# A change to a kernel

A Trainium2 kernel in raw Bass. Each change is traced through the code before it is run; then its result is given, and at the end why.

## The kernel

This version passes the check below. Parts that the changes do not touch are left out, as marked.

~~~python
import math
from contextlib import ExitStack
import concourse.bass as bass
from concourse import mybir
P = 128
NB, L, D = 2, 1024, 256
NT, TB = NB * L // P, L // P
KD = D // P
BLK = 512
NBLK = NB * L // BLK
S2, DC = 77, 192
CC = DC // 2
H0, DH0 = 16, 16
HG = 8
GW = HG * S2
BW = GW // 2
NCH = 5
NE, HID0 = 8, 512
# ... lines 19 to 25 left out
NSEL = 2
ST = (NSEL * NB * L + NE * (P - 1)) // P
FLOOR = -0.5 + 1.0 / 512
# ... lines 29 to 33 left out
HG_BANK = ((2, 3, 4, 5), (2, 3, 0, 1))
S_ORDER = ((0, 0), (1, 0), (2, 1), (3, 1), (0, 1), (1, 1), (2, 0), (3, 0))
ARENA = 37144
SCAT = 4
# ... lines 38 to 43 stand in the diff
BF16 = mybir.dt.bfloat16
I32, U32 = mybir.dt.int32, mybir.dt.uint32
U8 = mybir.dt.uint8
ALU = mybir.AluOpType
ACT = mybir.ActivationFunctionType
AX = mybir.AxisListType.X
# ... lines 50 to 53 left out
    def done(self, ins):
        self.n += 1
        ins.then_inc(self.sem, 1)
    def settle(self):
        self.eng.wait_ge(self.sem, self.n)
def build(nc, d, out, last="F"):
    ctx = ExitStack()
    with ctx:
        def sb(name, shape, dt=F32):
            return ctx.enter_context(nc.sbuf_tensor(name, shape, dt))
        def sem(name):
            return ctx.enter_context(nc.semaphore(name))
        stages = "ABCDEF"[:"ABCDEF".index(last) + 1]
        ps = ctx.enter_context(nc.psum_tensor("ps", [P, 8, BLK], F32))
        X = sb("X", [P, NT, D])
# ... lines 69 to 74 stand in the diff
        ramps = sb("ramps", [P, 2, R])
        trir = sb("trir", [P, P])
        halfpi = sb("halfpi", [P, 1])
        wq0, wo0 = sb("wq0", [P, KD, D]), sb("wo0", [P, KD, D])
        wk0, wv0 = sb("wk0", [CC, 2, D]), sb("wv0", [CC, 2, D])
        bias0 = sb("bias0", [P, 3, KD])
        ctxT = sb("ctxT", [CC, 2, NB * S2])
        wg0, wof = sb("wg0", [P, KD, NE]), sb("wof", [P, 4, D])
        wq1, wk1, wv1 = sb("wq1", [P, D]), sb("wk1", [CC, 2, P]), sb("wv1", [CC, 2, D])
        b1 = sb("b1", [P, HID1 // P])
        gb_ffn = sb("gb_ffn", [P, 2, KD])
        wx = sb("wx", [P, KD, D + NE])
        rows = sb("rows", [P, 9, D])
        BO0, BOF, GNI, BNI, GNO, BNO, B2, DSKIP, BEXP = range(9)
        mgate = sb("mgate", [P, 1])
        b1p = sb("b1p", [P, HID1 // P])
        tmask8, vmask8 = sb("tmask8", [P, NT], U8), sb("vmask8", [P, NB, S2], U8)
        bstat = sb("bstat", [P, TB + 2, 6])
        mv = sb("mv", [P, 3 * TB, 2])
        rstd = sb("rstd", [P, 3 * TB])
        arena = sb("arena", [P, ARENA])
        class Region:
            def __init__(self, at=0):
                self.at = at
            def take(self, *dims):
                n = math.prod(dims)
                v = arena[:, self.at:self.at + n]
                self.at += n
                assert self.at <= ARENA, self.at
                names = "abcd"[:len(dims)]
                if len(dims) > 1:
                    kw = {c: k for c, k in zip(names, dims)}
                    v = v.rearrange(f"p ({' '.join(names)}) -> p {' '.join(names)}", **kw)
                return v
        ra = Region()
        kblk, vblk = ra.take(2, NB, GW), ra.take(2, NB, GW)
        vwo = ra.take(NB, 2 * NCH, D)
        zA, zTA, qT = ra.take(TB, D), ra.take(KD, L), ra.take(2, L)
        Pb, PT = ra.take(4, GW), ra.take(2, NCH * P)
        kvT = ra.take(2, 2, NB * S2)
        mxA, smA = ra.take(4, HG), ra.take(4, HG)
        w1all = Region(ARENA - KD * NE * 2 * HID0).take(KD, NE, 2 * HID0)
        assert ra.at <= ARENA - KD * NE * 2 * HID0
        rb = Region()
        rb.take(8 * KW * R)
        rkern = Region()
        Pr, Pi, Qr, Qi = (rkern.take(KW, R) for _ in range(4))
        tk = [rkern.take(KW * R) for _ in range(4)]
        assert rkern.at == rb.at
        KT = rb.take(R, NS)
        zB = Region(2 * NB * GW).take(NT, D)
        assert TB * D <= 2 * NB * GW and (2 * NB * GW + NT * D) <= rkern.at
        zTB = rb.take(2, KD, BLK)
        xg, xTg = rb.take(2, D), rb.take(2, KD, P)
        sig, gt, bof = rb.take(2, HID0), rb.take(2, HID0), rb.take(2, D)
        rt = [rb.take(NT, NE) for _ in range(12)]
        r1 = [rb.take(NT) for _ in range(8)]
        r8 = [rb.take(NE) for _ in range(6)]
        pos = rb.take(NSEL, NT)
# ... lines 134 to 148 stand in the diff
        onerow = sb("onerow", [1, P], BF16)
        iota, pcol = sb("iota", [P, P]), sb("pcol", [P, 1])
        rk = Region()
# ... lines 152 to 154 left out
        keep_k = rk.at
        kp = sb("kp", [P, 20, P])
# ... lines 157 to 161 left out
        rc = Region(keep_k)
        U, XIN = rc.take(NT, D), rc.take(NT, D)
        AT, VW = rc.take(NT * P), rc.take(NB, 2, 2 * D)
        keep_c = rc.at
        uT = rc.take(2, KD, P)
        wqk = rc.take(KD, NB, SW)
        filmS = Region(rc.at).take(2, 2 * D)
# ... lines 169 to 179 left out
        keep_kl = rc.at
        wfilm = Region(keep_kl).take(KD, 2, 2 * D)
        FX = Region(keep_kl).take(16, P)
        XS0 = Region(keep_kl + 2048).take(4, 2, 2, D)
        yg = [Region(at).take(NSEL, 4, HID0) for at in (0, keep_k + NT * D, keep_kl + 2048, 0)]
        G, GT = Region(keep_kl + 2048 + 4096).take(2, HID0), Region(keep_k + 12 * D).take(2, 4, P)
        SD = Region(keep_kl - (L // P) * D).take(2, 2, 2 * D)
        rd = Region(keep_c)
        YF0, FI = rd.take(4, 4, D), rd.take(16, P)
        assert rd.at <= keep_kl - (L // P) * D
        XS1 = Region(keep_k + NT * D).take(4, 2, 2, D)
        YF1 = Region(keep_kl + 2048).take(4, 4, D)
        Hs = Region(keep_kl + 2048 + 4096).take(2, BLK)
        re_ = Region(keep_kl - (L // P) * D)
        xnE, xT = re_.take(4, D), re_.take(KD, BLK)
        hT = Region(keep_c).take(HID1 // P, BLK)
        rw = Region(keep_k - 4 * L)
        w1, w2 = rw.take(KD, HID1), rw.take(HID1 // P, D)
        rf = Region(keep_k + NT * D)
        zF, zTF = rf.take(2, 4, D), rf.take(KD, BLK)
        rf = Region()
        yF = rf.take(NT, D)
        lg, oh, r16 = rf.take(NT, NE), rf.take(NT, NE), rf.take(6, NT)
        assert rf.at <= keep_k - 4 * L
        fs = Region(keep_kl).take(8, NT, NE)
        scr_z = nc.dram_tensor("scr_z", [NT * P, D], F32, kind="Internal").ap()
        scr_g = nc.dram_tensor("scr_g", [(NSEL * NT + ST) * P, HID0], F32, kind="Internal").ap()
        scr_k = nc.dram_tensor("scr_k", [L, D], F32, kind="Internal").ap()
        names = """x_in0 x_in1 consts_in wA_in wB_in wC_in wE_in rows_in kparam_in dft_in
# ... lines 209 to 216 stand in the diff
            top_neg top_full exC ex_sum weighted xn_ready film_sb attn_ready AT_ps AT_sb film_ps xin_ready maskC vw_zero bfilm_in
            dfx_in sd_ready xf_ps xf_sb yf_ready inv_ps hs_sb unfolded fo_ps xt_ready
            lnE_stats lnE_rstd zE_ready xTE_ps xTE_sb b1p_ps b1p_sb hE_ps hE_sb oE_ps oE_read
# ... lines 220 to 225 left out
        def prow(name):
            return d[name].rearrange("(o d) -> o d", o=1).broadcast_to([P, D])
# ... lines 228 to 235 left out
        def ln_stats(v, own, src, n, at, signal, bs=0):
# ... lines 237 to 239 left out
            for j in range(n):
                ins = v.bn_aggr(mv[:, at + j, :], bstat[:, bs + j, :])
            ins.then_inc(s[signal], 1)
        def ln_rstd(p, own, n, at, stats, count, signal):
            p.wait_ge(s[stats], count)
            own.done(p.tensor_scalar(rstd[:, at:at + n], mv[:, at:at + n, 1], EPS, None, ALU.add))
            own.settle()
            p.tensor_tensor(rstd[:, at:at + n], rstd[:, at:at + n], neghalf[:, 0:n], ALU.pow).then_inc(s[signal], 1)
# ... lines 248 to 255 left out
        def bank(i, n=BLK):
            return ps[:, i, 0:n]
        @block.sync
        def _(sp):
# ... lines 260 to 272 left out
            sp.wait_ge(s["b1_zero"], 1)
# ... lines 274 to 296 left out
            sp.wait_ge(s["b1r_ready"], 3)
# ... lines 298 to 304 left out
            if "B" in stages:
                for i in range(NBLK):
                    sp.wait_ge(s["zB_ready"], 4 * i + 4)
                    sp.dma_start(scr_z.rearrange("(t p) n -> p t n", p=P)[:, 4 * i:4 * i + 4, :], zB[:, 4 * i:4 * i + 4, :])\
                        .then_inc(s["z_out"], 16)
                stage_end("sync", sp)
            if "C" in stages:
                for i in range(2):
                    sp.wait_ge(s[f"gs{i}"], 16 * ((ST + 1 - i) // 2))
# ... lines 314 to 355 left out
        def _(pe):
            def mm(o, l, r, first, final):
                return pe.matmul(o, l, r, start=first, stop=final)
# ... lines 359 to 381 left out
            for b in range(NB):
# ... lines 383 to 408 left out
                for step in range(NU + 3):
                    if step < NU:
# ... lines 411 to 413 left out
                        for c in range(2):
                            ins = mm(ps[:, 2 * (u % 2) + c, 0:BW], qT[:, g, t * P:(t + 1) * P],
                                     kblk[:, g, b, c * BW:(c + 1) * BW], True, True)
                        ins.then_inc(s["scores_ready"], 1)
                    if 0 <= step - 2 < NU:
# ... lines 419 to 422 left out
                        for c in range(NCH):
                            m = min(P, GW - c * P)
                            ins = pe.transpose(ps[0:m, 4 + c // 4, (c % 4) * P:(c % 4) * P + P],
                                               Pb[:, u % 4, c * P:c * P + m], ident[:])
                        ins.then_inc(s["pt_ps"], 1)
                    if 0 <= step - 3 < NU:
# ... lines 429 to 433 left out
                        for c in range(NCH):
                            m = min(P, GW - c * P)
                            ins = mm(ps[:, 6 + T % 2, 0:D], PT[0:m, u % 2, c * P:(c + 1) * P], vwo[0:m, b, g * NCH + c, :],
                                     g == 0 and c == 0, g == 1 and c == NCH - 1)
                        ins.then_inc(s["oA_ps"], 1)
# ... lines 439 to 445 stand in the diff
                            if n >= 2:
                                pe.wait_ge(s["zTB_sb"], n - 1)
# ... lines 448 to 478 stand in the diff
                def turn_x(u):
                    pe.wait_ge(s[f"gx{u % 2}"], 16 * (u // 2 + 1))
                    if u >= 2:
                        pe.wait_ge(s["xTg_sb"], u - 1)
                    for k in range(KD):
                        ins = pe.transpose(ps[:, 5 + u % 2, k * P:(k + 1) * P],
                                           xg[:, u % 2, k * P:(k + 1) * P], ident[:])
# ... lines 486 to 488 left out
                for st in range(ST + 2):
                    if st < ST:
# ... lines 491 to 495 left out
                        for half in range(2):
                            cols = slice(half * HID0, (half + 1) * HID0)
                            o = bank(2 * (u % 2) + half)
                            mm(o, picked[:, u:u + 1].broadcast_to([BROWS, P]), b1r[:, cols], True, False)
                            for k in range(KD):
                                ins = mm(o, xTg[:, u % 2, k, :],
                                         w1all[:, k, bass.ds(e, 1), cols].rearrange("p o n -> p (o n)"), False, k == KD - 1)
                        ins.then_inc(s["h_ps"], 1)
                        if u + 2 < ST:
# ... lines 505 to 519 left out
            if "C" in stages:
# ... lines 521 to 578 left out
                for step in range(NT + 1):
# ... lines 580 to 583 left out
                    if step >= 1:
# ... lines 585 to 588 left out
                        pe.transpose(ps[0:S2, 4, 0:P], a77[:, n % 2, :], ident[:]).then_inc(s["AT_ps"], 1)
# ... lines 590 to 725 left out
            if "F" in stages:
# ... lines 727 to 730 left out
                ohf = oh.rearrange("p t e -> p (t e)")
# ... lines 732 to 734 left out
                mm(bank(5, NT * NE), ones[:], ohf, True, True).then_inc(s["cum_ps"], 1)
        @block.scalar
        def _(a):
            own = Steps(a, s["own_a"])
            def copy(o, i):
                return a.activation(o, i, ACT.Copy)
# ... lines 741 to 746 left out
            for b in range(NB):
# ... lines 748 to 752 left out
                for h in range(2):
                    for g in range(2):
                        n = (b * 2 + h) * 2 + g
                        a.wait_ge(s["qT_ps"], n + 1)
                        a.activation(qT[:, g, h * BLK:(h + 1) * BLK], bank(6 + n % 2), ACT.Identity,
                                     bias=bias0[:, 0, g:g + 1]).then_inc(s["qT_sb"], 1)
                if b == 0:
                    for vb in range(NB):
                        for g in range(2):
                            for c in range(NCH):
                                n, m = (vb * 2 + g) * NCH + c, min(P, GW - c * P)
                                a.wait_ge(s["vwo_ps"], n + 1)
                                copy(vwo[0:m, vb, g * NCH + c, :], ps[0:m, 4 + n % 4, 0:D]).then_inc(s["vwo_sb"], 1)
                NU = 2 * TB
                for step in range(NU + 2):
                    if step < NU:
                        u = b * NU + step
                        a.wait_ge(s["scores_read"], u + 1)
                        a.activation(Pb[:, u % 4, :], Pb[:, u % 4, :], ACT.Exp, scale=1.0 / math.sqrt(DH0))\
                            .then_inc(s["probs_exp"], 1)
                    if step >= 2:
# ... lines 774 to 777 left out
                        last_rows = GW - 4 * P
                        own.done(copy(PT[:, u % 2, 0:4 * P], bank(4)))
                        copy(PT[0:last_rows, u % 2, 4 * P:5 * P], ps[0:last_rows, 5, 0:P]).then_inc(s["pt_sb"], 1)
            stage_end("scalar", a)
# ... lines 782 to 803 stand in the diff
                        a.wait_ge(s["h_ps"], u - 1)
                    copy(xTg[:, u % 2, :, :].rearrange("p k c -> p (k c)"), ps[:, 5 + u % 2, 0:D])\
                        .then_inc(s["xTg_sb"], 1)
# ... lines 807 to 816 left out
                for st in range(ST + 2):
                    if st < ST:
# ... lines 819 to 822 left out
                        a.activation(sig[:, u % 2, :], bank(2 * (u % 2) + 1), ACT.Sigmoid).then_inc(s["sig_ready"], 1)
                        if u + 2 < ST:
# ... lines 825 to 839 left out
                    if 0 <= c < KCH and part == 3:
                        a.wait_ge(s["kv_arg"], 2 * c + 2)
                        for mag in (Pr, Qr):
                            a.activation(mag, mag, ACT.Exp).then_inc(s["mag_ready"], 1)
                stage_end("scalar", a)
            if "C" in stages:
                a.wait_ge(s["prepC_ps"], 1)
                copy(k1T[:, :], bank(0, NB * S2)).then_inc(s["prepC_sb"], 1)
                for g in range(2):
                    a.wait_ge(s["prepC_ps"], 2 + g)
                    copy(vT1[:, g, :], bank(1 + g, NB * S2)).then_inc(s["prepC_sb"], 1)
                for b in range(NB):
                    for g in range(2):
                        a.wait_ge(s["prepC_ps"], 4 + 2 * b + g)
                        copy(wqk[:, g, b, :], bank(4 + 2 * b + g, SW)).then_inc(s["prepC_sb"], 1)
                for T in range(NT):
# ... lines 856 to 858 left out
                    copy(GT[:, T % 2, :, :].rearrange("p f c -> p (f c)"), bank(4 + T % 2)).then_inc(s["sumT_sb"], 1)
                def put_uT(n):
# ... lines 861 to 863 left out
                    copy(uT[:, n % 2, :, :].rearrange("p k c -> p (k c)"), ps[:, n % 2, 0:D]).then_inc(s["uT_sb"], 1)
# ... lines 865 to 868 left out
                def put_spectrum(i):
                    a.wait_ge(s["xf_ps"], i + 1)
                    copy(XS0[:, i // 2, i % 2, :, :].rearrange("p j n -> p (j n)"), bank(5)).then_inc(s["xf_sb"], 1)
# ... lines 872 to 874 left out
                for n in range(NT + 1):
# ... lines 876 to 895 left out
                    if n:
# ... lines 897 to 900 left out
                        copy(AT[0:S2, T * P:(T + 1) * P], ps[0:S2, 4, 0:P]).then_inc(s["AT_sb"], 1)
                        if T < TB:
                            a.wait_ge(s["ks_ps"], T + 1)
                            copy((KS0r, KS0i)[T // 4][:, T % 4, :], ps[:, 5, 0:D]).then_inc(s["ks_sb"], 1)
# ... lines 905 to 909 left out
                        copy(filmS[:, T % 2, :], bank(6 + T % 2)).then_inc(s["film_sb"], 1)
                put_spectrum(7)
                stage_end("scalar", a)
            if "D" in stages:
                a.wait_ge(s["sd_ready"], 4)
                for i, (m, ri) in enumerate(S_ORDER):
                    a.wait_ge(s["xf_ps"], 8 + i + 1)
                    copy(XS1[:, m, ri, :, :].rearrange("p j n -> p (j n)"), bank(i % 4)).then_inc(s["xf_sb"], 1)
                def put_H(b):
                    for q in range(2):
# ... lines 920 to 922 left out
                        copy(Hs[:, q, :], bank(HG_BANK[b][2 * q])).then_inc(s["hs_sb"], 1)
                put_H(0)
            if "E" in stages:
# ... lines 926 to 940 left out
                for i in range(NBLK):
# ... lines 942 to 953 left out
                    if i + 1 < NBLK:
                        put_xT(i + 1)
            if "F" in stages:
                put_zTF(NBLK - 2)
                put_zTF(NBLK - 1)
                a.wait_ge(s["lgF"], 1)
                a.activation(fs[:, 1], fs[:, 0], ACT.Exp).then_inc(s["lgF_exp"], 1)
        @block.gpsimd
        def _(p):
# ... lines 963 to 965 left out
                p.wait_ge(s["xbE"], n + 1)
                p.tensor_tensor(X[:, n, :], X[:, n, :], oE[:, n % 2, :], ALU.add).then_inc(s["xE_done"], 1)
            p.memset(b1s[0], 0.0).then_inc(s["b1_zero"], 1)
# ... lines 969 to 974 stand in the diff
            def front_A(b):
                ln_rstd(p, own, TB, 0, "lnA_stats", b + 1, "lnA_rstd")
            def bias_A(T):
# ... lines 978 to 980 left out
            for b in range(NB):
                p.wait_ge(s["zA_ready"], (b + 1) * TB)
                for st in range(2 * TB):
                    if b == 0 and st == 8:
                        front_A(1)
                    if b == 1 and st == 8 and "B" in stages:
                        ln_rstd(p, own, TB, 0, "lnB_stats", 1, "lnB_rstd")
# ... lines 988 to 991 left out
                    pv = Pb[:, u % 4, :].rearrange("p (h k) -> p h k", h=HG)
                    p.tensor_tensor(pv, pv, smA[:, u % 4, :].unsqueeze(2).broadcast_to([P, HG, S2]), ALU.mult)\
                        .then_inc(s["probs_norm"], 1)
# ... lines 995 to 1008 stand in the diff
                    if st < ST:
                        if st >= 2:
                            p.wait_ge(s["xTg_ps"], st - 1)
                        p.indirect_dma_start(xg[:, st % 2, :], None, scr_z,
                                             bass.IndirectOffsetOnAxis(ap=idsU[:, st:st + 1], axis=0))\
                            .then_inc(s[f"gx{st % 2}"], 16)
                    if st >= SCAT:
                        u = st - SCAT
                        p.wait_ge(s["g_ready"], u + 1)
                        p.indirect_dma_start(scr_g, bass.IndirectOffsetOnAxis(ap=destU[:, u:u + 1], axis=0),
                                             gt[:, u % 2, :], None).then_inc(s[f"gs{u % 2}"], 16)
# ... lines 1020 to 1025 stand in the diff
                    c, part = (st - KOFF) // KPARTS, (st - KOFF) % KPARTS
                    if 0 <= c < KCH and part == 5:
                        p.wait_ge(s["kp_par"], 1)
                        if c:
                            p.wait_ge(s["k_ps"], 2 * c)
                        for i, dst in enumerate((Pr, Qr)):
                            p.tensor_tensor(dst.rearrange("p (j c) r -> p j c r", j=2), chan(6, c),
                                            ramps[:, i, :].unsqueeze(1).unsqueeze(1).broadcast_to([P, 2, 16, R]), ALU.mult)\
# ... lines 1034 to 1121 left out
        def _(v):
            own = Steps(v, s["own_v"])
            def tt(o, x, y, op):
                own.done(v.tensor_tensor(o, x, y, op))
            def ts(o, x, c1, c2, op0, op1=ALU.bypass):
                own.done(v.tensor_scalar(o, x, c1, c2, op0, op1) if c2 is not None else v.tensor_scalar(o, x, c1, None, op0))
            def stt(o, x, c, y, op0, op1):
                return v.scalar_tensor_tensor(out=o, in0=x, scalar=c, in1=y, op0=op0, op1=op1)
            def bc(x, n):
                return x.unsqueeze(2).broadcast_to([x.shape[0], x.shape[1], n])
            def earlier_tiles(a, b, totals):
                own.done(v.memset(a, 0.0))
                own.settle()
                own.done(v.tensor_copy(a[:, 1:NT, :], totals[:, 0:NT - 1, :]))
                own.settle()
                shift = 1
                while shift < NT:
                    own.done(v.tensor_copy(b[:, 0:shift, :], a[:, 0:shift, :]))
                    tt(b[:, shift:NT, :], a[:, shift:NT, :], a[:, 0:NT - shift, :], ALU.add)
                    own.settle()
                    a, b, shift = b, a, 2 * shift
                return a
# ... lines 1144 to 1165 left out
            def split_bias(i):
                v.wait_ge(s["b1_in"], 48)
# ... lines 1168 to 1171 left out
                v.tensor_copy(b1r[part, :], x[part, :]).then_inc(s["b1r_ready"], 1)
                v.wait_ge(s["b1r_ready"], i + 1)
                if i < 2:
                    tt(rest[part, :], x[part, :], b1r[part, :], ALU.subtract)
                    own.settle()
            def front_B(b):
                ln_stats(v, own, lambda j: X[:, b * TB + j, :], TB, TB * b, "lnB_stats")
                v.wait_ge(s["lnB_rstd"], b + 1)
                for t in range(TB):
                    n = b * TB + t
# ... lines 1182 to 1187 stand in the diff
                    for b in range(NB):
                        v.tensor_tensor((kblk, vblk)[i][:, g, b, :].rearrange("p (h k) -> p h k", h=HG),
                                        kvT[:, i, g, b * S2:(b + 1) * S2].unsqueeze(1).broadcast_to([P, HG, S2]),
                                        bc(mask16[:], S2), ALU.mult).then_inc(s["kblk_ready"], 1)
            for b in range(NB):
                NU = 2 * TB
                for step in range(NU + 4):
# ... lines 1195 to 1201 left out
                    elif "B" in stages:
                        norm_within(step, lambda j: X[:, j, :], lambda j: zB[:, j, :], "zB_ready",
                                    "lnB_stats", ("lnB_rstd", 1), ("vwo_ps", 4 * NCH))
                    if step < NU:
# ... lines 1206 to 1208 left out
                        own.done(v.tensor_reduce(mxA[:, u % 4, :].rearrange("p (c h) -> p c h", c=2), sv, AX, ALU.max))
# ... lines 1210 to 1212 left out
                        v.tensor_tensor(Pb[:, u % 4, :].rearrange("p (c h k) -> p c h k", c=2, h=4), sv,
                                        mxA[:, u % 4, :].rearrange("p (c h) -> p c h", c=2).unsqueeze(3)
                                        .broadcast_to([P, 2, 4, S2]), ALU.subtract).then_inc(s["scores_read"], 1)
                    if 1 <= step <= NU:
                        u = b * NU + step - 1
                        v.wait_ge(s["probs_exp"], u + 1)
                        own.done(v.tensor_reduce(smA[:, u % 4, :], Pb[:, u % 4, :].rearrange("p (h k) -> p h k", h=HG), AX, ALU.add))
# ... lines 1220 to 1223 left out
                        v.wait_ge(s["oA_ps"], 2 * T + 2)
                        v.wait_ge(s["xbA"], T + 1)
                        v.tensor_tensor(X[:, T, :], X[:, T, :], ps[:, 6 + T % 2, 0:D], ALU.add).then_inc(s["xA_done"], 1)
# ... lines 1227 to 1233 stand in the diff
                    own.done(v.tensor_reduce(o, x, AX, kind))
                    own.settle()
                def tts(o, x, y, kind):
                    tt(o, x, y, kind)
                    own.settle()
# ... lines 1239 to 1327 stand in the diff
                    own.settle()
                    tt(o, o, r, ALU.subtract)
                    own.settle()
                    return stt(r, o, -1.0, o, ALU.mult, ALU.max)
# ... lines 1332 to 1337 left out
                def op(o, x, y, kind):
                    tt(q(o), q(x), q(y), kind)
                    own.settle()
                def turns(o, r, x):
                    ts(r, x, ROUND, -ROUND, ALU.add, ALU.add)
                    own.settle()
                    tt(o, x, r, ALU.subtract)
                    own.settle()
                def coefficients():
# ... lines 1347 to 1350 left out
                    ts(q(13), q(13), 1 / (2 * math.pi), None, ALU.mult)
                    own.settle()
                    turns(q(TURN), q(14), q(13))
                    stt(q(ABS), q(TURN), -1.0, q(TURN), ALU.mult, ALU.max).then_inc(s["kp_par"], 1)
# ... lines 1355 to 1389 left out
                for st in range(ST + 2):
                    if st < ST:
# ... lines 1392 to 1395 left out
                        v.tensor_tensor(gt[:, u % 2, :], bank(2 * (u % 2)), sig[:, u % 2, :], ALU.mult).then_inc(s["g_ready"], 1)
# ... lines 1397 to 1429 left out
            if "C" in stages:
# ... lines 1431 to 1437 left out
                for b in range(NB):
                    v.tensor_tensor(kb1[:, b, :].rearrange("p (h k) -> p h k", h=H1),
                                    k1T[:, b * S2:(b + 1) * S2].unsqueeze(1).broadcast_to([P, H1, S2]),
                                    bc(mask32[:], S2), ALU.mult).then_inc(s["prepC_v"], 1)
# ... lines 1442 to 1463 left out
                def film_rows():
# ... lines 1465 to 1470 left out
                    for b in range(NB):
                        for io in range(2):
# ... lines 1473 to 1483 left out
                            v.nop().then_inc(s["prepC_v"], 1)
# ... lines 1485 to 1505 left out
                for step in range(NT + 1):
# ... lines 1507 to 1515 left out
                    for r in range(TOPK // 8):
                        if n < NT:
                            cur = S if r == 0 else Rr
                            before = own.n
                            for h in range(H1):
                                if r:
                                    v.wait_ge(own.sem, before - H1 + h + 1)
                                own.done(v.max(top[:, par, h, 8 * r:8 * r + 8], hv(cur)[:, h, :]))
                            for h in range(H1):
                                v.wait_ge(own.sem, before + h + 1)
# ... lines 1526 to 1530 left out
                    if n < NT:
                        v.nop().then_inc(s["top_full"], 1)
                    if 2 <= step <= 9:
                        m = step - 2
                        v.wait_ge(s["ks_sb"], m + 1)
                        v.tensor_tensor((KSCr, KSCi)[m // 4][:, m % 4, :], ps[:, 5, D:2 * D], (KS0r, KS0i)[m // 4][:, m % 4, :],
                                        (ALU.add, ALU.subtract)[m % 4 // 2]).then_inc(s["ks_done"], 1)
# ... lines 1538 to 1553 left out
            if "D" in stages:
# ... lines 1555 to 1595 left out
                def second_block_end(b, r):
# ... lines 1597 to 1604 left out
                    v.tensor_tensor(Z, Z, tmpD[:, 1], (ALU.subtract, ALU.add)[r]).then_inc(s["yf_ready"], 1)
# ... lines 1606 to 1719 left out
            if "F" in stages:
# ... lines 1721 to 1729 left out
                v.tensor_tensor(fs[:, 0], lg, bc(r16[:, 0, :], NE), ALU.subtract).then_inc(s["lgF"], 1)
# ... lines 1731 to 1736 left out
                v.tensor_tensor(oh, oh, bc(r16[:, 1, :], NE), ALU.is_equal).then_inc(s["oh_ready"], 1)
# ... lines 1738 to 1742 left out
                before = earlier_tiles(fs[:, 2], fs[:, 3], bank(5, NT * NE).rearrange("p (t e) -> p t e", e=NE))
# ... lines 1744 to 1751 left out
                for T in range(NT):
                    stt(X[:, T, :], yF[:, T, :], r16[:, 5, T:T + 1], X[:, T, :], ALU.mult, ALU.add).then_inc(s["xF_ready"], 1)
# ... lines 1754 to 1757 left out
def host_inputs(inp):
# ... lines 1759 to 1774 left out
    fwd = np.concatenate([np.cos(ang), -np.sin(ang)], 1)
    fwd[:, N // 2] = 1.0 - 2.0 * (np.arange(N // 2) % 2)
    o["c_dftf"] = fwd.astype(np.float32)
    def half_step(t, m, ri):
        freq = 4 * p[None, :].astype(np.int64) + FREQ[m]
        a = np.pi * (((2 * t[:, None].astype(np.int64) + 1) * freq) % (2 * N)) / N
        w = (np.cos(a), -np.sin(a))[ri]
# ... lines 1782 to 1785 left out
    o["c_dftx"] = np.concatenate([half_step(ts_[k], m, ri) for ri in range(2) for m in range(4) for k in range(2)], 1)\
        .astype(np.float32)
    weight = np.full((4, 2, P), 2.0 / N)
    weight[0, :, 0] /= 2
    o["c_dfti"] = np.concatenate([half_step(ts_[q], m, ri).T * weight[m, ri][:, None]
                                  for q in range(2) for m in range(4) for ri in range(2)], 1).astype(np.float32)
# ... lines 1792 to 1794 left out
    def columns(*v):
        return np.concatenate([x.reshape(-1, P) for x in v]).T
    o["bias0"] = columns(A["L0_xattn_bq"], bkv[:, 0].reshape(D), bkv[:, 1].reshape(D))
    o["ctxT"] = A["ctx_768"].reshape(NB * S2, DC).T
    o["wq0"], o["wo0"] = A["L0_xattn_Wq"].T, A["L0_xattn_Wo"].T
    o["wg0"], o["wof"] = A["L0_ffn_Wg"].T, A["L0_ffn_Wo"].T
    o["w1t"] = A["L0_ffn_W1"].transpose(0, 2, 1)
    o["b1e"] = A["L0_ffn_b1"]
# ... lines 1803 to 1809 stand in the diff
        o["L1_xattn_" + n] = A["L1_xattn_" + n]
    o["b_film"] = np.concatenate([A["L1_xattn_b_film_in"], A["L1_xattn_b_film_out"]])[None]
    o["L0_xattn_bo"], o["L0_ffn_bo"], o["L1_ffn_b_expert"] = A["L0_xattn_bo"], A["L0_ffn_bo"], A["L1_ffn_b_expert"]
    o["gb_ffn"] = columns(A["L1_xattn_g_ffn"], A["L1_xattn_b_ffn"])
    o["b1"] = columns(A["L1_xattn_b1"])
    o["wx"] = np.concatenate([A["L1_ffn_w_expert"], A["L1_ffn_w_gate"]], 1)
# ... lines 1816 to 1818 left out
    o["text_mask"] = mirrored(A["mask_BxS_bf1"]).view(np.uint8).reshape(NT, P).T
    o["vision_mask"] = A["mask_BxS2_bf1"].view(np.uint8)
    return {k: np.ascontiguousarray(x) for k, x in o.items()}
# ... lines 1822 to 1832 left out
~~~

## The check

Each version is built for the chip and then run in the instruction-level simulator with its race detector on. The run must end, and the outputs must be finite and agree with the reference within bounds. A version can fail by a data race, a semaphore race, a deadlock, NaN or inf, wrong values, a read of memory that it has not written, or a refusal by the build. The simulator fills memory that was never written with NaN and refuses most reads of bytes that still belong to an earlier tile.

## Change 1, to the kernel above

~~~diff
--- before.py
+++ after.py
@@ -38,6 +38,7 @@
 BROWS = 2 * 32 + NE
 HUGE = 1.0e30
 TAKEN = -3.0e38
+LOW_POOL = (3, 5, 7)
 ROUND = 1.5 * 2.0 ** 23
 EPS = 1e-5
 F32 = mybir.dt.float32
@@ -69,6 +70,7 @@
         ident = sb("ident", [P, P])
         ones = sb("ones", [P, P])
         tri = sb("tri", [P, P])
+        trib, onesb = sb("trib", [P, P], BF16), sb("onesb", [P, P], BF16)
         neghalf, negone = sb("neghalf", [P, 8]), sb("negone", [P, H1])
         mask16, mask32 = sb("mask16", [P, HG]), sb("mask32", [P, H1])
         desc8 = sb("desc8", [P, 4, NE])
@@ -134,15 +136,19 @@
         phi, plo = rb.take(NSEL, NT), rb.take(NSEL, NT)
         ends8, te = rb.take(ST, NE), rb.take(ST)
         idw = [rb.take(ST) for _ in range(4)]
-        hieq = rb.take(2, 4, ST)
+        oh2, both = rb.take(NSEL, NT, NE), rb.take(NSEL, NT, NE)
+        tri8, m88, idcol = rb.take(NE, NE), rb.take(NE, NE), rb.take(NSEL * NT)
+        ohb = rb.take(NT * NE // 2).bitcast(BF16).rearrange("p (t e) -> p t e", e=NE)
+        cnt8 = rb.take(NE)
+        hival = Region().take(NSEL * NT, ST)
+        low_at = [NSEL * NT * ST] + [rkern.at - BLK * (3 - i) for i in range(3)] + [rkern.at + BLK * i for i in range(4)]
+        lowhot = [Region(at).take(4, P) for at in low_at]
+        assert low_at[0] + BLK <= 2 * NB * GW and low_at[1] >= 2 * NB * GW + NT * D
         assert rb.at <= ARENA - KD * NE * 2 * HID0
         cw = sb("cw", [P, NSEL + 1, NT])
         idsU, destU = sb("idsU", [P, ST], U32), sb("destU", [P, ST], U32)
         slotid = sb("slotid", [P, ST])
         teI = sb("teI", [P, ST], I32)
-        lowhot = wq0[:].rearrange("p k n -> p (k n)").bitcast(BF16).rearrange("p (a b c) -> p a b c", a=2, b=4)
-        hihot = wo0[:].rearrange("p k n -> p (k n)").bitcast(BF16)[:, 0:16 * ST]\
-            .rearrange("p (a b c d) -> p a b c d", a=2, b=4, c=2)
         b1r = sb("b1r", [BROWS, 2 * HID0], BF16)
         picked = sb("picked", [BROWS, ST], BF16)
         erow = sb("erow", [BROWS, 1])
@@ -209,8 +215,8 @@
             own_v own_p own_a stage_end
             lnA_stats lnA_rstd zA_ready zTA_ps zTA_sb qT_ps qT_sb kv_ps kv_sb kblk_ready vwo_ps vwo_sb
             scores_ready scores_read probs_exp probs_sum probs_norm pt_ps pt_sb oA_ps xA_done xbA
-            lnB_stats lnB_rstd zB_ready zTB_ps zTB_sb lgT_ps lgT_sb lgB_ps lgB_exp0 lgB_exp ohB_ready cntB_ps
-            hieq_ready low_ready hi_ready table_ps route_ready w1all_in b1_zero b1_in b1r_ready z_out
+            lnB_stats lnB_rstd zB_ready zTB_ps zTB_sb lgT_ps lgB_step lgB_exp cntB_ps
+            pos_ready low_ready lowp_ready hi_ready cw_ready table_ps route_ready w1all_in b1_zero b1_in b1r_ready z_out
             gx0 gx1 xTg_ps xTg_sb h_ps sig_ready g_ready gs0 gs1 sum_ready sumT_ps sumT_sb oB_ps gy0 gy1 xB_done
             kp_exp kp_par kv_arg mag_ready k_trig k_sin k_used k_ps k_sb k_out k_in w2_in wfilm_in ks_ps ks_sb ks_done
             lnC_stats lnC_rstd u_ready uT_ps uT_sb lnU_rstd prepC_ps prepC_sb prepC_v sC_ps sC_read
@@ -439,7 +445,7 @@
             stage_end("tensor", pe)
             if "B" in stages:
                 pe.wait_ge(s["wB_in"], 64)
-                for i in range(NBLK + 2):
+                for i in range(NBLK + 1):
                     if i < NBLK:
                         for n in range(4 * i, 4 * i + 4):
                             pe.wait_ge(s["zB_ready"], n + 1)
@@ -448,31 +454,30 @@
                             for k in range(KD):
                                 ins = pe.transpose(ps[:, n % 2, k * P:(k + 1) * P], zB[:, n, k * P:(k + 1) * P], ident[:])
                             ins.then_inc(s["zTB_ps"], 1)
-                    if 1 <= i <= NBLK:
-                        pe.wait_ge(s["zTB_sb"], 4 * i)
-                        if i >= 2:
-                            pe.wait_ge(s["lgT_sb"], i - 1)
-                        for k in range(KD):
-                            ins = mm(ps[0:NE, 3, :], wg0[:, k, :], zTB[:, (i - 1) % 2, k, :], k == 0, k == KD - 1)
+                    if i:
+                        for n in range(4 * i - 4, 4 * i):
+                            pe.wait_ge(s["zTB_sb"], n + 1)
+                            for k in range(KD):
+                                ins = mm(ps[:, 2, n * NE:(n + 1) * NE], zTB[:, (i - 1) % 2, k, n % 4 * P:(n % 4 + 1) * P],
+                                         wg0[:, k, :], k == 0, k == KD - 1)
                         ins.then_inc(s["lgT_ps"], 1)
-                    if i >= 2:
-                        pe.wait_ge(s["lgT_sb"], i - 1)
-                        for t in range(4):
-                            n = 4 * (i - 2) + t
-                            ins = pe.transpose(ps[:, 2, n * NE:(n + 1) * NE], sig[0:NE, i % 2, t * P:(t + 1) * P],
-                                               ident[0:NE, 0:NE])
-                        ins.then_inc(s["lgB_ps"], 1)
-                pe.wait_ge(s["ohB_ready"], 1)
-                ohf = rt[7].rearrange("p t e -> p (t e)")
-                mm(bank(4, NT * NE), tri[:], ohf, True, True)
-                mm(bank(5, NT * NE), ones[:], ohf, True, True).then_inc(s["cntB_ps"], 1)
+                pe.wait_ge(s["lgB_step"], 2)
+                mm(bank(5, NE), ones[:], cnt8, True, True).then_inc(s["cntB_ps"], 1)
+                cum = bank(4, NT * NE).rearrange("p (t e) -> p t e", e=NE)
+                mm(cum, trib[:], ohb, True, False)
+                for t in range(NT - 1):
+                    ins = mm(cum[:, t + 1:NT, :], onesb[:], ohb[:, t:t + 1, :].broadcast_to([P, NT - 1 - t, NE]), False, t == NT - 2)
+                ins.then_inc(s["cntB_ps"], 1)
                 for i in range(NSEL * NT // 4):
-                    pe.wait_ge(s["low_ready"], i + 1)
                     pe.wait_ge(s["hi_ready"], i + 1)
+                    if i in LOW_POOL:
+                        pe.wait_ge(s["lowp_ready"], LOW_POOL.index(i) + 1)
+                    else:
+                        pe.wait_ge(s["low_ready"], i + 1 - sum(k < i for k in LOW_POOL))
                     for j in range(4):
-                        ins = mm(bank(6, 2 * ST), lowhot[:, i % 2, j, :], hihot[:, i % 2, j, :, :].rearrange("p a b -> p (a b)"),
+                        ins = mm(bank(6, ST), lowhot[i][:, j, :], hival[:, 4 * i + j, :],
                                  i + j == 0, i == NSEL * NT // 4 - 1 and j == 3)
-                    ins.then_inc(s["table_ps"], 1)
+                ins.then_inc(s["table_ps"], 1)
                 pe.wait_ge(s["route_ready"], 1)
                 pe.wait_ge(s["w1all_in"], 16 * NE)
                 pe.wait_ge(s["b1r_ready"], 3)
@@ -782,22 +787,16 @@
             if "B" in stages:
                 a.wait_ge(s["kparam_in"], 16 * 6)
                 a.activation(kp[:, 5, :], kp[:, 4, :], ACT.Exp).then_inc(s["kp_exp"], 1)
-                for i in range(NBLK + 1):
-                    if i < NBLK:
-                        for t in range(4):
-                            n = 4 * i + t
-                            a.wait_ge(s["zTB_ps"], n + 1)
-                            if i >= 2 and t == 0:
-                                a.wait_ge(s["lgT_ps"], i - 1)
-                            copy(zTB[:, i % 2, :, t * P:(t + 1) * P], ps[:, n % 2, 0:D].rearrange("p (k c) -> p k c", k=KD))\
-                                .then_inc(s["zTB_sb"], 1)
-                    if i >= 1:
-                        a.wait_ge(s["lgT_ps"], i)
-                        if i >= 3:
-                            a.wait_ge(s["lgB_ps"], i - 2)
-                        copy(sig[0:NE, (i - 1) % 2, :], ps[0:NE, 3, :]).then_inc(s["lgT_sb"], 1)
-                a.wait_ge(s["lgB_exp0"], 1)
+                for n in range(NT):
+                    i, t = n // 4, n % 4
+                    a.wait_ge(s["zTB_ps"], n + 1)
+                    if i >= 2 and t == 0:
+                        a.wait_ge(s["lgT_ps"], i - 1)
+                    copy(zTB[:, i % 2, :, t * P:(t + 1) * P], ps[:, n % 2, 0:D].rearrange("p (k c) -> p k c", k=KD))\
+                        .then_inc(s["zTB_sb"], 1)
+                a.wait_ge(s["lgB_step"], 3)
                 a.activation(rt[1], rt[0], ACT.Exp).then_inc(s["lgB_exp"], 1)
+                a.activation(r1[3], r1[2], ACT.Exp).then_inc(s["lgB_exp"], 1)
                 def put_x(u):
                     a.wait_ge(s["xTg_ps"], u + 1)
                     if u >= 2:
@@ -969,6 +968,7 @@
             own.done(p.memset(neghalf[:], -0.5))
             own.done(p.memset(negone[:], -1.0))
             own.done(p.memset(ones[:], 1.0))
+            own.done(p.memset(onesb[:], 1.0))
             own.done(p.memset(onerow[:], 1.0))
             own.done(p.memset(halfpi[:], math.pi / 2))
             own.settle()
@@ -995,14 +995,13 @@
             stage_end("gpsimd", p)
             if "B" in stages:
                 ln_rstd(p, own, TB, TB, "lnB_stats", 2, "lnB_rstd")
-                for i in range(NSEL * NT // 4):
-                    number = iota[:, 4 * i + 1:4 * i + 5].unsqueeze(2).broadcast_to([P, 4, ST])
-                    p.wait_ge(s["hieq_ready"], i + 1)
-                    if i >= 2:
-                        p.wait_ge(s["table_ps"], i - 1)
-                    own.done(p.tensor_tensor(hihot[:, i % 2, :, 0, :], hieq[:, i % 2], number, ALU.mult))
-                    p.tensor_scalar(hihot[:, i % 2, :, 1, :], hieq[:, i % 2], pcol[:, 0:1], None, ALU.mult)\
-                        .then_inc(s["hi_ready"], 1)
+                p.wait_ge(s["pos_ready"], 1)
+                for i in LOW_POOL:
+                    for j in range(4):
+                        c = 4 * i + j
+                        ins = p.tensor_scalar(lowhot[i][:, j, :], iota[:], plo.rearrange("p k t -> p (k t)")[:, c:c + 1], None,
+                                              ALU.is_equal)
+                    ins.then_inc(s["lowp_ready"], 1)
                 p.wait_ge(s["route_ready"], 1)
                 p.wait_ge(s["z_out"], 16 * NBLK)
                 for st in range(ST + SCAT):
@@ -1020,6 +1019,8 @@
                     if st >= SCAT and st % 2 == 0 and st < SCAT + 2 * NT:
                         T = (st - SCAT) // 2
                         own.settle()
+                        if T == 0:
+                            p.wait_ge(s["cw_ready"], 1)
                         own.done(p.tensor_scalar(bof[:, T % 2, :], rows[:, BOF, :], cw[:, NSEL, T:T + 1], None, ALU.mult))
                         own.settle()
                         own.done(p.tensor_tensor(X[:, T, :], X[:, T, :], bof[:, T % 2, :], ALU.add))
@@ -1182,6 +1183,7 @@
                     normalise(v, zB[:, n, :], X[:, n, :], n).then_inc(s["zB_ready"], 1)
             front_A(0)
             v.wait_ge(s["consts_in"], 16 * 9)
+            own.done(v.tensor_copy(trib[:], tri[:]))
             for i in range(2):
                 for g in range(2):
                     v.wait_ge(s["kv_sb"], 2 * i + g + 1)
@@ -1227,7 +1229,11 @@
             stage_end("vector", v)
             if "B" in stages:
                 front_B(1)
-                v.wait_ge(s["lgB_ps"], NBLK)
+                tt(tri8, iota[:, 0:NE].unsqueeze(1).broadcast_to([P, NE, NE]), bc(iota[:, 0:NE], NE), ALU.is_le)
+                ts(idcol, iota[:, 0:NSEL * NT], float(P), 1.0, ALU.mult, ALU.add)
+                own.settle()
+                ts(idcol, idcol, pcol[:, 0:1], None, ALU.add)
+                v.wait_ge(s["lgT_ps"], NBLK)
                 lgp = bank(2, NT * NE).rearrange("p (t e) -> p t e", e=NE)
                 desc16 = desc8[:, 0, :].unsqueeze(1).broadcast_to([P, NT, NE])
                 def red(o, x, kind):
@@ -1239,89 +1245,86 @@
                 def recip(o, x):
                     own.done(v.reciprocal(o, x))
                     own.settle()
-                red(r1[0], lgp, ALU.max)
-                v.tensor_tensor(rt[0], lgp, bc(r1[0], NE), ALU.subtract).then_inc(s["lgB_exp0"], 1)
-                v.wait_ge(s["lgB_exp"], 1)
-                red(r1[1], rt[1], ALU.add)
-                recip(r1[2], r1[1])
-                tts(rt[2], rt[1], bc(r1[2], NE), ALU.mult)
-                for r in range(2):
-                    red(r1[3 + r], rt[2], ALU.max)
-                    tts(rt[3], rt[2], bc(r1[3 + r], NE), ALU.is_equal)
+                top1, top2 = r1[0], r1[1]
+                for r, logits, best in ((0, lgp, top1), (1, rt[2], top2)):
+                    red(best, logits, ALU.max)
+                    tts(rt[3], logits, bc(best, NE), ALU.is_equal)
                     tts(rt[3], rt[3], desc16, ALU.mult)
                     red(r1[5], rt[3], ALU.max)
-                    tts(rt[4 + r], rt[3], bc(r1[5], NE), ALU.is_equal)
+                    tts(oh2[:, r], rt[3], bc(r1[5], NE), ALU.is_equal)
                     if r == 0:
-                        own.done(stt(rt[2], rt[4], -2.0, rt[2], ALU.mult, ALU.add))
+                        own.done(stt(rt[2], oh2[:, 0], -HUGE, lgp, ALU.mult, ALU.add))
                         own.settle()
-                v.tensor_tensor(rt[7], rt[4], rt[5], ALU.add).then_inc(s["ohB_ready"], 1)
-                tts(r1[6], r1[3], r1[4], ALU.add)
-                ts(r1[6], r1[6], 1e-9, None, ALU.add)
-                own.settle()
-                recip(r1[7], r1[6])
-                for k in range(NSEL):
-                    tt(cw[:, k, :], r1[3 + k], r1[7], ALU.mult)
-                own.settle()
-                tt(cw[:, NSEL, :], cw[:, 0, :], cw[:, 1, :], ALU.add)
+                v.tensor_tensor(ohb, oh2[:, 0], oh2[:, 1], ALU.add).then_inc(s["lgB_step"], 1)
+                v.wait_ge(s["lgB_step"], 1)
+                v.tensor_reduce(cnt8, ohb.rearrange("p t e -> p e t"), AX, ALU.add).then_inc(s["lgB_step"], 1)
+                tt(r1[2], top2, top1, ALU.subtract)
+                own.settle()
+                v.tensor_tensor(rt[0], lgp, bc(top1, NE), ALU.subtract).then_inc(s["lgB_step"], 1)
                 v.wait_ge(s["cntB_ps"], 1)
-                tot = bank(5, NT * NE).rearrange("p (t e) -> p t e", e=NE)
-                before = earlier_tiles(rt[8], rt[9], tot)
-                tts(r8[0], before[:, NT - 1, :], tot[:, NT - 1, :], ALU.add)
-                tts(rt[10], before, bank(4, NT * NE).rearrange("p (t e) -> p t e", e=NE), ALU.add)
-                tts(rt[10], rt[10], rt[7], ALU.subtract)
-                ts(r8[1], r8[0], 1.0 / P, (P - 1.0) / P + FLOOR, ALU.mult, ALU.add)
-                own.settle()
-                ts(r8[1], r8[1], ROUND, -ROUND, ALU.add, ALU.add)
-                own.settle()
-                a_, c_, shift = r8[1], r8[2], 1
-                while shift < NE:
-                    own.done(v.tensor_copy(c_[:, 0:shift], a_[:, 0:shift]))
-                    tts(c_[:, shift:NE], a_[:, shift:NE], a_[:, 0:NE - shift], ALU.add)
-                    a_, c_, shift = c_, (r8[3] if c_ is r8[2] else r8[2]), 2 * shift
-                end = a_
-                tts(r8[4], end, r8[1], ALU.subtract)
-                ts(r8[4], r8[4], float(P), None, ALU.mult)
-                own.settle()
-                tts(rt[10], rt[10], r8[4].unsqueeze(1).broadcast_to([P, NT, NE]), ALU.add)
-                for k in range(NSEL):
-                    tts(rt[11], rt[10], rt[4 + k], ALU.mult)
-                    red(pos[:, k, :], rt[11], ALU.add)
+                pad, end, start = r8[0], r8[1], r8[2]
+                ts(pad, bank(5, NE), 1.0 / P, (P - 1.0) / P + FLOOR, ALU.mult, ALU.add)
+                own.settle()
+                ts(pad, pad, ROUND, -ROUND, ALU.add, ALU.add)
+                own.settle()
+                tts(m88, tri8, pad.unsqueeze(1).broadcast_to([P, NE, NE]), ALU.mult)
+                red(end, m88, ALU.add)
+                tts(start, end, pad, ALU.subtract)
+                ts(start, start, float(P), -1.0, ALU.mult, ALU.add)
+                own.settle()
+                v.wait_ge(s["cntB_ps"], 2)
+                tts(rt[10], bank(4, NT * NE).rearrange("p (t e) -> p t e", e=NE),
+                    start.unsqueeze(1).broadcast_to([P, NT, NE]), ALU.add)
+                tts(both, oh2, rt[10].unsqueeze(1).broadcast_to([P, NSEL, NT, NE]), ALU.mult)
+                red(pos, both, ALU.add)
                 ts(phi, pos, 1.0 / P, FLOOR, ALU.mult, ALU.add)
                 own.settle()
                 ts(phi, phi, ROUND, -ROUND, ALU.add, ALU.add)
                 own.settle()
-                own.done(stt(plo, phi, -float(P), pos, ALU.mult, ALU.add))
-                own.settle()
+                v.scalar_tensor_tensor(out=plo, in0=phi, scalar=-float(P), in1=pos, op0=ALU.mult, op1=ALU.add)\
+                    .then_inc(s["pos_ready"], 1)
+                v.wait_ge(s["pos_ready"], 1)
+                hicol, locol = (x.rearrange("p k t -> p (k t)") for x in (phi, plo))
                 for i in range(NSEL * NT // 4):
-                    if i >= 2:
-                        v.wait_ge(s["table_ps"], i - 1)
-                    ph = bc(phi.rearrange("p k t -> p (k t)")[:, 4 * i:4 * i + 4], ST)
-                    v.tensor_tensor(hieq[:, i % 2], iota[:, 0:ST].unsqueeze(1).broadcast_to([P, 4, ST]), ph, ALU.is_equal)\
-                        .then_inc(s["hieq_ready"], 1)
-                    pl = plo.rearrange("p k t -> p (k t)")[:, 4 * i:4 * i + 4]
-                    v.tensor_tensor(lowhot[:, i % 2, :, :], iota[:].unsqueeze(1).broadcast_to([P, 4, P]), bc(pl, P),
-                                    ALU.is_equal).then_inc(s["low_ready"], 1)
+                    for c in range(4 * i, 4 * i + 4):
+                        ins = v.tensor_scalar(hival[:, c, :], iota[:, 0:ST], hicol[:, c:c + 1], idcol[:, c:c + 1],
+                                              ALU.is_equal, ALU.mult)
+                    ins.then_inc(s["hi_ready"], 1)
+                    if i not in LOW_POOL:
+                        v.tensor_tensor(lowhot[i], iota[:].unsqueeze(1).broadcast_to([P, 4, P]),
+                                        bc(locol[:, 4 * i:4 * i + 4], P), ALU.is_equal).then_inc(s["low_ready"], 1)
                 tts(ends8, end.unsqueeze(1).broadcast_to([P, ST, NE]), bc(iota[:, 0:ST], NE), ALU.is_le)
                 red(te, ends8, ALU.add)
                 ts(te, te, NE - 1.0, None, ALU.min)
                 own.settle()
                 own.done(v.tensor_copy(teI[:], te))
                 ts(picked[:], te[0:BROWS, :], erow[:, 0:1], None, ALU.is_equal)
-                v.wait_ge(s["table_ps"], NSEL * NT // 4)
-                hi, lo = ps[:, 6, 0:ST], ps[:, 6, ST:2 * ST]
-                ts(idw[0], lo, -float(P), None, ALU.add)
-                own.settle()
-                own.done(stt(idw[1], hi, float(P), idw[0], ALU.mult, ALU.add))
-                own.done(stt(idw[2], hi, 0.0, slotid[:], ALU.is_equal, ALU.mult))
-                ts(idw[3], hi, NT + 0.5, -float(NT * P), ALU.is_ge, ALU.mult)
-                own.settle()
-                tt(idw[2], idw[2], idw[1], ALU.add)
-                tt(idw[3], idw[3], idw[1], ALU.add)
-                own.settle()
-                own.done(v.tensor_copy(destU[:], idw[2]))
-                ts(idw[3], idw[3], 0.0, None, ALU.max)
-                own.settle()
-                v.tensor_copy(idsU[:], idw[3]).then_inc(s["route_ready"], 1)
+                v.wait_ge(s["table_ps"], 1)
+                tab = bank(6, ST)
+                own.done(stt(idw[2], tab, 0.0, slotid[:], ALU.is_equal, ALU.mult))
+                ts(idw[3], tab, NT * P + 0.5, -float(NT * P), ALU.is_ge, ALU.mult)
+                own.settle()
+                own.done(stt(idw[0], tab, -1.0, idw[2], ALU.add, ALU.add))
+                own.done(stt(idw[1], tab, -1.0, idw[3], ALU.add, ALU.add))
+                own.settle()
+                own.done(v.tensor_copy(destU[:], idw[0]))
+                ts(idsU[:], idw[1], 0.0, None, ALU.max)
+                own.settle()
+                v.nop().then_inc(s["route_ready"], 1)
+                v.wait_ge(s["lgB_exp"], 2)
+                red(r1[4], rt[1], ALU.add)
+                recip(r1[5], r1[4])
+                tts(r1[6], r1[3], r1[5], ALU.mult)
+                tts(r1[7], r1[5], r1[6], ALU.add)
+                ts(r1[7], r1[7], 1e-9, None, ALU.add)
+                own.settle()
+                recip(r1[7], r1[7])
+                tt(cw[:, 0, :], r1[5], r1[7], ALU.mult)
+                tt(cw[:, 1, :], r1[6], r1[7], ALU.mult)
+                own.settle()
+                tt(cw[:, NSEL, :], cw[:, 0, :], cw[:, 1, :], ALU.add)
+                own.settle()
+                v.nop().then_inc(s["cw_ready"], 1)
                 v.wait_ge(s["z_out"], 16 * NBLK)
                 def turns4(o, r):
                     ts(r, o, ROUND, -ROUND, ALU.add, ALU.add)
@@ -1803,7 +1806,7 @@
     o["c_erow"] = np.where(p[:BROWS] % 32 < NE, p[:BROWS] % 32, -1).astype(np.float32)[:, None]
     o["c_iota"] = np.tile(np.arange(P, dtype=np.float32), (P, 1))
     o["c_pcol"] = np.arange(P, dtype=np.float32)[:, None]
-    o["c_slot"] = ((NSEL * NT + 1 + np.arange(ST)[None, :]) * P + p[:, None]).astype(np.float32)
+    o["c_slot"] = ((NSEL * NT + np.arange(ST)[None, :]) * P + p[:, None] + 1).astype(np.float32)
     o["wq1"] = A["L1_xattn_Wq"].T
     for n in ("Wk", "Wv", "W_film_in", "W_film_out", "W1", "W2", "b2", "D_skip", "g_norm_in", "b_norm_in",
               "g_norm_out", "b_norm_out", "log_dt"):
~~~

### Trace

1. Hunks in order.
- `LOW_POOL = (3, 5, 7)` is added.
- `trib` and `onesb` (bf16, [128,128]) are added, 512 B per partition together.
- The arena drops `hieq` and adds `oh2`, `both`, `tri8`, `m88`, `idcol`, `ohb`, `cnt8`. `hival` (32 x ST) and eight fp32 `lowhot` tiles are overlaid. The bf16 overlays of `wq0`/`wo0` go.
- Semaphores: `lgT_sb`, `lgB_ps`, `lgB_exp0`, `ohB_ready`, `hieq_ready` go. `lgB_step`, `pos_ready`, `lowp_ready`, `cw_ready` come.
- PE: logits are written token-major in bank 2, counts in bank 5, the running count in bank 4, the table in bank 6.
- Scalar: `zTB` copies and two exps.
- Pool: `onesb` memset, three `lowhot` tiles, a `cw_ready` wait.
- Vector: `trib`, routing arithmetic, and `cw` moved after `route_ready`.
- Host: `c_slot` is re-based.

2. Arena sums. ST = (4096 + 1016)//128 = 39. `hieq` was 312 words. The new takes are 256+256+64+64+32+64+8 = 744, growth 432 words. The limit is 37144 - 16384 = 20760. The chan view "p (j c) r" with 2 x 16 gives KW = 32. R and NS are left out. The second half of the new assert needs 256·R - 1536 >= 2464 + 4096 = 6560, which R = 32 meets (6656). With it, everything except `KT` comes to 16883 words, so the limit holds while R·NS <= 3877. The whole K is L·D/128 = 2048 words per partition, and four `lowhot` tiles from `rkern.at` also span 2048. The exact NS is not printed, so this stays a residual build risk.

3. SBUF total. The visible tensors, arena 148576 B included, come near 211.6 kB with the new 512 B, against about 208 KiB = 212992 B usable. Lines 157-161, H1 and HID1 are not printed, so the total cannot be formed. A second residual build risk.

4. Do the overlays hit live data? `hival` covers words 0..1248 and `lowhot[0]` 1248..1760, below `zB` at 2464. `lowhot[1..3]` cover 6656..8192 if R = 32, above the end of `zB` at 6560; the z_out DMA reads only `zB`. Stage A tenants lie behind `stage_end`, whose body is unprinted but which already separated them from the upper half of `zB`. `lowhot[4..7]` lie in `KT`, or spill into `zTB` if `KT` is small. `v.wait_ge(s["lgT_ps"], NBLK)` comes before either case, and Pool inherits it through `pos_ready`. `Pr`/`Qr` are rewritten only after `route_ready`, which follows the `table_ps` wait.

5. Logit loop. i=0: transposes of tiles 0-3. i=1: tiles 4-7, then logits 0-3 waiting `zTB_sb` 1..4, `lgT_ps`=1. i=2: tile 10 waits `zTB_sb` >= 9; scalar copy 8 needs `lgT_ps` >= 1, already issued at i=1. i=4: logits 12-15 wait for 13..16; copy 12 needs `lgT_ps` >= 2. No cycle arises. Buffer i%2 is rewritten only after block i-2 was read. Each `k == 0` start clears bits in all of bank 2, but earlier column groups are complete and, as the Trainium skill's PSUM page states, only bits are cleared and data stays.

6. Top two. `red(best, logits, ALU.max)` settles, `desc16` breaks ties, and `oh2[:, 0]` masks with `-HUGE`. 0 times -1e30 is a zero, so other logits survive. Each instruction has one PSUM input at most.

7. Can `lgB_step` reach 2 without `cnt8`? `ohb` makes 1, and vector waits for 1 before the `cnt8` reduce, which makes 2. The third increment sits behind `own.settle()` on the `r1[2]` subtraction, itself queued after `cnt8`. The ScalarE/VectorE queues are strict FIFO by the skill's PSUM page, so 2 means `cnt8`. Scalar waits for 3, and `r1[2]` was settled before that instruction issued.

8. `trib`: copied after `consts_in` reaches 16*9 and covered by vector settles long before `lgB_step`. `onesb`: Pool settles after the memset, then raises `lnA_rstd`, which leads through vector to PE. Both are written before their first read.

9. Running count. The first matmul, `mm(cum, trib[:], ohb, True, False)`, sets the bits of all 128 columns of bank 4. Then t=0 adds tile 0 to tiles 1..15, t=7 adds to 8..15, t=14 adds to tile 15 alone. All are bf16 zeros and ones, exact in fp32 sums. Vector reads bank 5 after `cntB_ps` 1 while PE fills bank 4: different banks. Bank 4 is read after 2.

10. Positions. `tri8` is inner <= outer, so `end` is the inclusive sum of `pad`. `start = 128*(end-pad) - 1` plus an inclusive count gives the zero-based slot. `both` has three free dimensions, as the existing `Pb` subtract does. `plo` completes under `pos_ready` before either engine reads it.

11. Table handshakes. `low_ready` is raised for i = 0,1,2,4,6; PE expects 1,2,3,4,5. `lowp_ready` expects 1,2,3 for 3,5,7. `hi_ready` rises once per four writes, by the last in a FIFO. On Pool the four tiles' last instruction carries the increment: the GPSIMD page says each core takes the next after its own share and completion needs all eight, so the last covers the earlier three. Both matmul operands are fp32; both pointer scalars of `hival` are fp32. Every i has its own buffer, so dropping the per-i `table_ps` waits leaves no overwrite. Whether `is_equal` in `tensor_scalar` is allowed on Pool, the Trainium skill does not say.

12. Decoding. `idcol` = 128c + p + 1, so an empty slot reads 0. `idw[0]` = tab - 1, or tab - 1 + slotid with slotid = (32+s)·128 + p + 1, giving (32+s)·128 + p. The largest is 70·128 + 127 = 9087, inside 71·128 rows. id 2047 gives tab 2048 < 2048.5, and id 2048 is reduced to 0. Empty gives max(-1, 0) = 0. The values agree with the old formula.

13. Weights. p1 = 1/sum and p2 = exp(top2-top1)/sum, divided by p1+p2+1e-9, as before. Scalar runs its exps before `put_x`, so `lgB_exp` 2 needs nothing later. Vector then raises `cw_ready`; Pool waits for it at T = 0 before its first `cw` read. No loop of waits forms. The `nop` increments stand behind settles, so their dispatch-time firing is harmless.

14. Bank reuse. Banks 0-3, 5 and 6 are taken by the expert loop after `route_ready`, by which time vector has settled its reads of 2, 4, 5 and 6. Scalar's reads of 0 and 1 ended at `zTB_sb` 16.

15. Weighing. No certain fault appears. The riskiest new access is the `lowhot`/`hival` overlay, closed by the `lgT_ps` wait, the `pos_ready` wait and the asserts. What remains is a space or operand refusal resting on unprinted constants. A pass is expected.

Verdict before the run: it passes the check (chance of passing: 85 in 100).

### Result

The version passed the check. It also gave the right result on a Trainium2 chip.

## Why change 1 passed

A near version read memory that it had not written, or went out of bounds:

~~~text
RuntimeError: Attempt to read data for sbuf tensor trib (id: 10) accessed memory that's uninitialized
~~~

From that version to this one:

~~~diff
--- before.py
+++ after.py
@@ -969,4 +969,5 @@
             own.done(p.memset(negone[:], -1.0))
             own.done(p.memset(ones[:], 1.0))
+            own.done(p.memset(onesb[:], 1.0))
             own.done(p.memset(onerow[:], 1.0))
             own.done(p.memset(halfpi[:], math.pi / 2))
@@ -1183,4 +1184,5 @@
             front_A(0)
             v.wait_ge(s["consts_in"], 16 * 9)
+            own.done(v.tensor_copy(trib[:], tri[:]))
             for i in range(2):
                 for g in range(2):
~~~

The weakest place is the pair of new bf16 constants. `trib` and `onesb` only get space from `sb(...)`; nothing loads them from the host, as `tri` is loaded. PE reads them in `mm(cum, trib[:], ohb, True, False)` and in the loop over `onesb[:]`.

Two lines fill them. `own.done(v.tensor_copy(trib[:], tri[:]))` runs after `v.wait_ge(s["consts_in"], 16 * 9)`. `own.done(p.memset(onesb[:], 1.0))` runs among Pool's first memsets. The check states the deciding rule: memory never written holds NaN, and a read of it fails.

The near version differs only by lacking these two lines. Its message names `trib`, the operand PE reaches first; `onesb` would likely have failed next, not run alone.

Order holds too. The copy counts on `own_v`, and later `own.settle()` calls wait for that count before vector raises `lgB_step` to 2; PE waits with `pe.wait_ge(s["lgB_step"], 2)` ahead of both matmuls. Pool's `own.settle()` follows the `onesb` memset and precedes the `lnA_rstd` signal. The logit path to `lgB_step` therefore comes long after both writes.

The trace in hindsight. Step 8 decided it: it names the writer of `trib` and of `onesb` and puts both before PE's first read, the fault of the near version. Its link from `lnA_rstd` through vector to PE rested partly on left-out lines.

The pass settles the doubts left to unprinted constants: the arena sum of step 2 (16883 words besides `KT`, leaving 3877), the SBUF total of step 3, and the overlay bounds of step 4, which assumed R = 32. It also settles for this build the `is_equal` on Pool that step 11 left open.

To carry over. When a change adds constant tiles, such as low-precision copies for a new matmul, find for each name the instruction that fills it and the waits that put that write before the first read; allocating the tile writes nothing.
